# A change to a kernel

A Trainium2 kernel in raw Bass. Each change is traced through the code before it is run; then its result is given, and at the end why.

## The inputs

The reference program's inputs, by name, type and shape:

~~~text
x: float32 [8, 256, 256]
ctx_512: float32 [8, 1601, 64]
L0_xattn_Wq: float32 [2048, 256]
L0_xattn_w_kc_q: float32 [16, 128, 192]
L0_xattn_w_kc_kv: float32 [16, 128, 64]
L0_xattn_W_qr: float32 [16, 192, 64]
L0_xattn_W_kr: float32 [16, 64, 64]
L0_xattn_Wo: float32 [256, 2048]
L0_ffn_W_r: float32 [256, 1]
L0_ffn_b_r: float32 [1]
L0_ffn_W1: float32 [256, 1024]
L0_ffn_b1: float32 [1024]
L0_ffn_W2: float32 [1024, 256]
L0_ffn_b2: float32 [256]
L0_ffn_position_ids: int32 [4, 512]
L0_ffn_cache_position: int32 [512]
L1_xattn_Wq: float32 [256, 256]
L1_xattn_Wkv_expand: float32 [512, 64]
L1_xattn_Wout: float32 [256, 256]
L1_ffn_Wg: float32 [256, 8]
L1_ffn_W1: float32 [8, 256, 352]
L1_ffn_W3: float32 [8, 256, 352]
L1_ffn_W2: float32 [8, 352, 256]
L1_ffn_sw1: float32 [256, 352]
L1_ffn_sw3: float32 [256, 352]
L1_ffn_sw2: float32 [352, 256]
~~~

## The kernel

This version passes the check below. Parts that the changes do not touch are left out, as marked.

~~~python
from contextlib import ExitStack
import numpy as np
import concourse.bass as bass
from concourse import mybir
ALU = mybir.AluOpType
ACT = mybir.ActivationFunctionType
F32 = mybir.dt.float32
F16 = mybir.dt.float16
BF16 = mybir.dt.bfloat16
U32 = mybir.dt.uint32
AX = mybir.AxisListType
P = 128
BF_NP = mybir.dt.np(BF16)
B, S, D = 8, 256, 256
L = 1601
ST = S // P
NT = B * ST
# ... lines 18 to 21 left out
HALF = DCQ // 2
# ... lines 23 to 25 left out
REM = HALF - (P - HALF)
# ... lines 27 to 29 left out
SHIFT_ROWS = 16
# ... lines 31 to 52 left out
    link(nc.vector.scalar_tensor_tensor(out=tmp, in0=var, scalar=EPS, in1=tmp, op0=ALU.add, op1=ALU.mult))
    link(nc.vector.tensor_scalar(tmp, tmp, -0.5, 1.5, ALU.mult, ALU.add))
    link(nc.vector.tensor_tensor(rstd, rstd, tmp, ALU.mult))
def phase_weights(nc, ctx, t, keep):
    def sb(name, shape, dt=F32):
        return ctx.enter_context(nc.sbuf_tensor(name, shape, dt))
    def sem(name):
        return new_semaphore(nc, name)
# ... lines 61 to 71 left out
    w2 = sb("a_w2", [P, H0, DK * DCQ])
# ... lines 73 to 95 left out
    ident = sb("a_ident", [P, P])
# ... lines 97 to 106 left out
    m_scaled, stored = sem("m_scaled"), sem("a_stored")
# ... lines 108 to 119 left out
    with nc.Block() as block:
# ... lines 121 to 294 left out
        def _(dve):
            count = [0]
            def link(ins):
                count[0] += 1
                ins.then_inc(chain, 1)
                dve.wait_ge(chain, count[0])
# ... lines 301 to 320 left out
            def pieces(h, part):
                g, rows = h // 2, w2[:, h, :].rearrange("p (a k) -> p a k", k=HALF)
# ... lines 323 to 380 left out
    def sb(name, shape, dt=F32):
        return ctx.enter_context(nc.sbuf_tensor(name, shape, dt))
    def sem(name):
        return new_semaphore(nc, name)
# ... lines 385 to 419 left out
            def link(ins):
                count[0] += 1
                ins.then_inc(chain, 1)
                dve.wait_ge(chain, count[0])
# ... lines 424 to 467 left out
def phase_attention0(nc, ctx, t, keep):
    def sb(name, shape, dt=F32):
        return ctx.enter_context(nc.sbuf_tensor(name, shape, dt))
    def sem(name):
        return new_semaphore(nc, name)
# ... lines 473 to 498 left out
    psS = [ctx.enter_context(nc.psum_tensor(f"c_psS{i}", [P, 1024], F32)) for i in range(2)]
# ... lines 500 to 514 left out
    sent = [sem(f"sent{i}") for i in range(2)]
    zeroed = sem("c_zeroed")
# ... lines 517 to 529 left out
    def refill_scores(queue, b, g):
        c0, c1 = GROUPS[g][0] * P, min(GROUPS[g][1] * P, L)
        for part, whole in ((kk1, KK1), (kk2, KK2)):
            queue.dma_start(part[:, c0:c1], whole[:, bass.ds(b * L + c0, c1 - c0)]).then_inc(in_kk[g], 16)
# ... lines 534 to 537 left out
    with nc.Block() as block:
        @block.sync
        def _(sp):
# ... lines 541 to 555 left out
            sp.sem_inc(sent[0], 16)
            sp.sem_inc(sent[1], 16)
            def step(n, p, u, last=None, x=None):
# ... lines 559 to 598 left out
                sp.dma_start(t["acc_scr"][n], acc[u % 2][:]).then_inc(sent[u % 2], 16)
# ... lines 600 to 614 left out
            for u in range(2):
                sp.wait_ge(sent[u], 16 + 16 * (H0 // 2))
# ... lines 617 to 620 left out
            for u in range(2):
                sp.wait_ge(sent[u], 16 + 16 * (N // 2))
# ... lines 623 to 632 left out
        def _(pe):
# ... lines 634 to 708 left out
            pe.sem_inc(pv_done, 4)
# ... lines 710 to 772 left out
        def _(act):
            def q_high(p, slot):
                act.wait_ge(qk_full, p + 1)
                for u in range(2):
                    rows = slice(u * DC, (u + 1) * DC)
                    nc.scalar.activation(q1[slot + u][rows, :], psQ[rows, S:2 * S], ACT.Copy).then_inc(qh_done, 1)
            def q_other(p, slot):
                act.wait_ge(qh_done, 4 * p + 2)
                for u in range(2):
                    rows, other = slice(u * DC, (u + 1) * DC), slice((1 - u) * DC, (2 - u) * DC)
                    nc.scalar.activation(q1[slot + u][other, :], q1[slot + u][rows, :], ACT.Copy).then_inc(qh_done, 1)
            def shift_copy(n, slot):
                act.wait_ge(shift_full, n + 1)
                for st in range(ST):
                    last = nc.scalar.activation(q2[slot][0:2 * SHIFT_ROWS, st * P:(st + 1) * P],
                                                shiftT[st * 2 * SHIFT_ROWS:(st + 1) * 2 * SHIFT_ROWS, :], ACT.Copy)
                last.then_inc(shift_done, 1)
            def exp(n, g, slot):
# ... lines 791 to 796 left out
                nc.scalar.activation(prob[g][0:r, 0:w], psS[g % 2][0:r, 0:w], ACT.Exp, bias=keep["ln1024"][0:r, :],
                                     scale=exp_scale[slot][0:r, :]).then_inc(exp_done, 1)
# ... lines 799 to 802 left out
            act.sem_inc(exp_done, 2)
            act.sem_inc(pv_drained, 1)
# ... lines 805 to 810 left out
            with act.Fori(0, N // AHEAD) as j:
                for u in range(AHEAD):
# ... lines 813 to 823 left out
                    act.wait_ge(sent[u % 2], 16 * (2 * j + u // 2) + 16)
                    nc.scalar.activation(acc[u % 2][:].rearrange("p s w -> p (s w)"), psV[:, 0:ST * W],
                                         ACT.Copy).then_inc(pv_drained, 1)
        @block.vector
        def _(dve):
# ... lines 829 to 838 left out
            def add_first(p):
                dve.wait_ge(turnA, 3 * p + 3)
                nc.vector.tensor_tensor(roped[:, 0:2, :].rearrange("p e s -> p (e s)"), psQ[:],
                                        ropeB[:, 0:2, :].rearrange("p e s -> p (e s)"), ALU.add).then_inc(ropedA, 1)
            def turn_second(p):
                dve.wait_ge(qR_full, p + 1)
                for e in range(2):
                    rows, other = slice(e * REM, (e + 1) * REM), slice((1 - e) * REM, (2 - e) * REM)
# ... lines 847 to 851 left out
            def add_second(p):
                dve.wait_ge(turnR, 3 * p + 3)
                nc.vector.tensor_tensor(roped[:, 2, :], psQ[:, 0:S], ropeB[:, 2, :], ALU.add).then_inc(ropedR, 1)
            def q_low(p, slot):
                dve.wait_ge(qh_done, 4 * p + 2)
                for u in range(2):
                    rows = slice(u * DC, (u + 1) * DC)
# ... lines 859 to 884 left out
            for slot in range(AHEAD):
                nc.vector.memset(q2[slot][2 * SHIFT_ROWS:DC, :], 0.0).then_inc(zeroed, 1)
            dve.wait_ge(zeroed, AHEAD)
# ... lines 888 to 953 left out
def phase_project0(nc, ctx, t, keep, x):
    def sb(name, shape, dt=F32):
        return ctx.enter_context(nc.sbuf_tensor(name, shape, dt))
    def sem(name):
        return new_semaphore(nc, name)
# ... lines 959 to 961 left out
    ident = sb("d_ident", [P, P])
# ... lines 963 to 968 left out
    in_c = sem("d_in_c")
# ... lines 970 to 973 left out
    with nc.Block() as block:
# ... lines 975 to 987 left out
        def _(dve):
            def combine(b, u, j):
# ... lines 990 to 992 left out
                nc.vector.tensor_tensor(cs[u][:].rearrange("p s h d -> p h s d"), acc[u][:, :, :, 0:DC],
                                        acc[u][:, :, :, DC:2 * DC], ALU.add).then_inc(chain, 1)
                dve.wait_ge(chain, 4 * b + 2)
                dve.sem_inc(cs_read, 1)
# ... lines 997 to 1004 left out
                dve.sem_inc(cs_ready, 1)
            def add_rows(b):
                for s in range(ST):
                    dve.wait_ge(o_full, 2 * b + s + 3)
                    xt = x[:, bass.ds(2 * b + s, 1), :].rearrange("p o d -> p (o d)")
                    nc.vector.tensor_tensor(xt, xt, psO[s][:, 0:D], ALU.add).then_inc(o_done, 1)
            dve.sem_inc(cs_read, 2)
            dve.sem_inc(o_done, 2)
# ... lines 1013 to 1023 left out
        def _(pe):
            pe.wait_ge(in_c, 16)
            pe.wait_ge(keep["in_wvo"], 16)
            pe.sem_inc(t_full, 8)
            pe.sem_inc(o_full, 2)
# ... lines 1029 to 1048 left out
        def _(act):
            act.dma_start(ident[:], t["ident"]).then_inc(in_c, 16)
            act.dma_start(x[:], t["x"].rearrange("b (s p) d -> p (b s) d", p=P)).then_inc(in_x, 16)
            act.sem_inc(t_done, 4)
            with act.Fori(0, B // 2) as j:
                for u in range(2):
                    b = 2 * j + u
                    for s in range(ST):
                        for half in range(2):
# ... lines 1058 to 1060 left out
                            nc.scalar.activation(
                                cT[s][:, 4 * half:4 * half + 4, :].rearrange("p g c -> p (g c)"),
                                psT[2 * s + half][:], ACT.Copy).then_inc(t_done, 1)
class Norm:
    POOL_TILES = 3
    def __init__(self, nc, ctx, t, x, xn, xT, tag, banks):
        def sb(name, shape, dt=F32):
            return ctx.enter_context(nc.sbuf_tensor(tag + name, shape, dt))
        def sem(name):
            return new_semaphore(nc, tag + name)
        self.nc, self.t, self.x, self.xn, self.xT, self.banks = nc, t, x, xn, xT, banks
        self.ident = sb("n_ident", [P, P])
# ... lines 1073 to 1086 left out
    def sync(self, sp):
        sp.dma_start(self.ident[:], self.t["ident"]).then_inc(self.in_ident, 16)
# ... lines 1089 to 1091 left out
    def vector(self, dve):
        nc = self.nc
        count = [0]
        def link(ins):
            count[0] += 1
            ins.then_inc(self.chain, 1)
            dve.wait_ge(self.chain, count[0])
        link(nc.vector.memset(self.eps[:], EPS))
        layer_norm_stats(dve, nc, self.agg_done, self.x, self.stats, self.agg, NT)
        dve.sem_inc(self.var_ready, 1)
        dve.wait_ge(self.root_ready, 1)
        rstd_refined(nc, link, self.rstd[:], self.root[:], self.agg, self.tmp[:])
        dve.sem_inc(self.rstd_ready, 1)
# ... lines 1105 to 1130 left out
    def scalar_columns(self, act):
        nc = self.nc
        for g in range(NT // 2):
            act.wait_ge(self.full, g + 1)
            nc.scalar.activation(self.xT[:, :, 256 * g:256 * (g + 1)],
                                 self.banks[g % len(self.banks)][:].rearrange("p (c s) -> p c s", c=DK),
                                 ACT.Copy).then_inc(self.done, 1)
CAP = 64
DFF = 1024
FT = DFF // P
# ... lines 1141 to 1143 left out
OUT_OF_RANGE = 16384.0
def phase_ffn0(nc, ctx, t, x, xn, xT):
    def sb(name, shape, dt=F32):
        return ctx.enter_context(nc.sbuf_tensor("e_" + name, shape, dt))
    def sem(name):
        return new_semaphore(nc, "e_" + name)
# ... lines 1150 to 1159 left out
    w2 = sb("w2", [P, FT, D])
    rows = sb("rows", [P, NT * P])
# ... lines 1162 to 1166 left out
    slot = sb("slot", [P, NT])
    base = sb("base", [P, NT])
    gate = sb("gate", [P, NT])
# ... lines 1170 to 1176 left out
    in_c, in_w = sem("in_c"), sem("in_w")
# ... lines 1178 to 1181 left out
    h_full, h_done, y_full, y_done = sem("h_full"), sem("h_done"), sem("y_full"), sem("y_done")
# ... lines 1183 to 1185 left out
    with nc.Block() as block:
        @block.sync
        def _(sp):
            norm.sync(sp)
            sp.dma_start(upper[:], t["upper"]).then_inc(in_c, 16)
            sp.dma_start(iota[:], t["iota"]).then_inc(in_c, 16)
            sp.dma_start(base[:], t["cap_base"]).then_inc(in_c, 16)
            sp.dma_start(wr[:], t["L0_ffn_W_r"].rearrange("(c d) o -> d (c o)", d=P),
                         allow_slow_non_contiguous=True).then_inc(in_c, 16)
            sp.dma_start(br[:], t["L0_ffn_b_r"].partition_broadcast(P)).then_inc(in_c, 16)
            sp.dma_start(b1[:], t["L0_ffn_b1"].rearrange("(f p) -> p f", p=P),
                         allow_slow_non_contiguous=True).then_inc(in_w, 16)
            sp.dma_start(b2[:], t["L0_ffn_b2"].partition_broadcast(P)).then_inc(in_w, 16)
            sp.dma_start(w1[:], t["L0_ffn_W1"].rearrange("(c d) f -> d c f", d=P)).then_inc(in_w, 16)
            sp.dma_start(w2[:], t["L0_ffn_W2"].rearrange("(f p) d -> p f d", p=P)).then_inc(in_w, 16)
# ... lines 1201 to 1204 left out
        def _(dve):
            norm.vector(dve)
            count = [0]
            def link(ins):
                count[0] += 1
                ins.then_inc(chain, 1)
                dve.wait_ge(chain, count[0])
            link(nc.vector.memset(onesf[:], 1.0))
            link(nc.vector.memset(onesb[:], 1.0))
            dve.wait_ge(in_c, 80)
# ... lines 1215 to 1217 left out
            for k in range(NB):
                dve.wait_ge(r_full, k + 1)
                nc.vector.tensor_scalar(rows[:, k * 512:(k + 1) * 512], ps[k][:], br[:, 0:1], None,
                                        ALU.add).then_inc(r_done, 1)
# ... lines 1222 to 1251 left out
            for k in range(SEL_T + 1):
                if k < SEL_T:
                    dve.wait_ge(y_full, k + 1)
                    nc.vector.tensor_tensor(y[:, k, :], ps[k][:, 0:D], b2[:], ALU.add).then_inc(y_done, 1)
                for j in range(max(k - 1, 0) * TPS, k * TPS):
                    dve.wait_ge(b_full, j + 1)
                    nc.vector.scalar_tensor_tensor(out=x[:, j, :], in0=ps[4 + j % 4][:, 0:D],
                                                   scalar=gate[:, j:j + 1], in1=x[:, j, :],
                                                   op0=ALU.mult, op1=ALU.add).then_inc(b_done, 1)
        @block.tensor
        def _(pe):
            def put_back(j):
                pe.wait_ge(y_done, j // TPS + 1)
# ... lines 1265 to 1276 left out
            pe.wait_ge(in_c, 80)
# ... lines 1278 to 1301 left out
            pe.wait_ge(in_w, 64)
# ... lines 1303 to 1313 left out
            for k in range(SEL_T):
# ... lines 1315 to 1317 left out
                mm.then_inc(y_full, 1)
# ... lines 1319 to 1323 left out
        def _(act):
            norm.scalar_root(act)
            norm.scalar_columns(act)
            for g in range(NT // 4):
                act.wait_ge(pt_full, g + 1)
                nc.scalar.activation(pickT[:, 4 * g:4 * g + 4, :].rearrange("p j c -> p (j c)"), ps[4 + g][:],
                                     ACT.Copy).then_inc(pt_done, 1)
            act.wait_ge(in_w, 64)
# ... lines 1332 to 1341 left out
def phase_qkv1(nc, ctx, t, x, xn, xT, qT, kT, v, vm):
    def sb(name, shape, dt=F32):
        return ctx.enter_context(nc.sbuf_tensor("f_" + name, shape, dt))
    def sem(name):
        return new_semaphore(nc, "f_" + name)
# ... lines 1347 to 1355 left out
    in_c, in_wq = sem("in_c"), sem("in_wq")
# ... lines 1357 to 1360 left out
    with nc.Block() as block:
        @block.sync
        def _(sp):
            norm.sync(sp)
            sp.dma_start(wkv[:], t["L1_xattn_Wkv_expand"].rearrange("(c e) d -> e c d", e=P)).then_inc(in_c, 16)
            for b in range(B):
                sp.dma_start(c[:, b * ST:(b + 1) * ST, :],
                             t["ctx_512"][b, 0:S, :].rearrange("(s p) d -> p s d", p=P)).then_inc(in_c, 16)
# ... lines 1369 to 1376 left out
        def _(pe):
            pe.wait_ge(norm.in_ident, 16)
            pe.wait_ge(in_c, 16 * (1 + B))
# ... lines 1380 to 1423 left out
        def _(act):
            norm.scalar_root(act)
            act.wait_ge(a_full, 1)
            nc.scalar.activation(wkvT[:], psA[0][0:DC, :], ACT.Copy).then_inc(a_done, 1)
            for g in range(NQ):
                act.wait_ge(a_full, 2 + g)
                nc.scalar.activation(cT[:, g * 512:(g + 1) * 512], psA[(1 + g) % 3][0:DC, :],
                                     ACT.Copy).then_inc(a_done, 1)
            act.wait_ge(a_full, 2 + NQ)
            nc.scalar.activation(wqT[:].rearrange("p c e -> p (c e)"), psA[(1 + NQ) % 3][:],
                                 ACT.Copy).then_inc(a_done, 1)
            for e in range(DK):
                for g in range(NQ):
                    n = 2 + NQ + e * NQ + g
                    act.wait_ge(a_full, n + 1)
                    nc.scalar.activation(kT[:, e, g * 512:(g + 1) * 512], psA[n % 3][:],
                                         ACT.Copy).then_inc(a_done, 1)
# ... lines 1441 to 1454 left out
def phase_attention1(nc, ctx, t, x, qT, kT, v, vm):
    def sb(name, shape, dt=F32):
        return ctx.enter_context(nc.sbuf_tensor("g_" + name, shape, dt))
    def sem(name):
        return new_semaphore(nc, "g_" + name)
    ident = sb("ident", [P, P])
# ... lines 1461 to 1475 left out
    psS = [ctx.enter_context(nc.psum_tensor(f"g_psS{i}", [P, 1024], F32)) for i in range(2)]
# ... lines 1477 to 1479 left out
    in_c, wo_full, wo_done = sem("in_c"), sem("wo_full"), sem("wo_done")
# ... lines 1481 to 1505 left out
    with nc.Block() as block:
        @block.sync
        def _(sp):
            sp.dma_start(ident[:], t["ident"]).then_inc(in_c, 16)
            sp.dma_start(identb[:], t["identb"]).then_inc(in_c, 16)
            sp.dma_start(causal[:], t["causal"]).then_inc(in_c, 16)
            sp.dma_start(hmask[:], t["hmask"]).then_inc(in_c, 16)
            sp.dma_start(wo[:], t["L1_xattn_Wout"].rearrange("(c e) d -> e c d", e=P)).then_inc(in_c, 16)
            def queries(b, u):
                sp.dma_start(q[u][:], qT[:, :, bass.ds(b * S, S)]).then_inc(in_q[u], 16)
# ... lines 1516 to 1524 left out
        def _(pool):
# ... lines 1526 to 1536 left out
            pool.wait_ge(in_c, 80)
# ... lines 1538 to 1547 left out
        def _(pe):
            def scores(b, k, u):
                js, w, st = unit(k)
                hh = k // 3
                slot = psS[k % 2]
# ... lines 1553 to 1555 left out
                j0, step = js[0], js[1] - js[0]
                for i in range(2):
                    rows = slice(i * 64, (i + 1) * 64)
# ... lines 1559 to 1614 left out
            pe.wait_ge(in_c, 80)
# ... lines 1616 to 1620 left out
            pe.sem_inc(t_full, 1)
            pe.sem_inc(pv_done, 2)
# ... lines 1623 to 1647 left out
        def _(act):
# ... lines 1649 to 1660 left out
            def drain_t(b, k):
# ... lines 1662 to 1664 left out
                nc.scalar.activation(pT[k % 2][:, 1024 - ACT_COLS:], psT[:, 1024 - ACT_COLS:],
                                     ACT.Copy).then_inc(pt_act, 1)
            def copy_r(b, hh):
# ... lines 1668 to 1670 left out
                nc.scalar.activation(rT[:], psX[:, 0:S], ACT.Copy).then_inc(r_copied, 1)
            act.sem_inc(exp_done, 1)
            act.sem_inc(r_copied, 1)
# ... lines 1674 to 1688 left out
        def _(dve):
# ... lines 1690 to 1703 left out
            def reciprocals(b, hh):
# ... lines 1705 to 1708 left out
                nc.vector.tensor_copy(recx[:].rearrange("p s h w -> p (s h) w"),
                                      rec[:].unsqueeze(2).broadcast_to([P, ST * NH, HD])).then_inc(r_ready, 1)
# ... lines 1711 to 1715 left out
            def add(b):
                dve.wait_ge(p_full, b + 1)
                rows = x[:, bass.ds(b * ST, ST), :]
                nc.vector.tensor_tensor(rows, rows, psX[:].rearrange("p (s d) -> p s d", s=ST),
                                        ALU.add).then_inc(p_done, 1)
            dve.wait_ge(wo_full, 1)
            nc.vector.tensor_copy(woT[:].rearrange("p c e -> p (c e)"), psX[:]).then_inc(wo_done, 1)
            dve.sem_inc(pt_done, 1)
            dve.sem_inc(o_done, 1)
            dve.sem_inc(p_done, 1)
# ... lines 1726 to 1743 left out
            with dve.Fori(0, B // 2 - 1) as j:
                batch(2 * j + 1, 1)
                batch(2 * j + 2, 0)
            batch(B - 1, 1)
            normalise(B - 1, 1)
# ... lines 1749 to 1762 stand in the diff
    rank = sb("rank", [P, E1])
    ebase = sb("ebase", [P, E1])
    sw1 = sb("sw1", [P, DK, HID])
    sw3 = sb("sw3", [P, DK, HID])
    sw2 = sb("sw2", [P, FTN, D])
    w1 = [sb(f"w1_{i}", [P, DK, HID]) for i in range(2)]
# ... lines 1769 to 1779 stand in the diff
    tot = sb("tot", [P, NT])
    val = sb("val", [P, NT, E1])
    oh = sb("oh", [P, NT, E1])
    ohb = sb("ohb", [P, NT, E1], BF16)
    cum = sb("cum", [P, NT, E1])
# ... lines 1785 to 1813 stand in the diff
        sp.dma_start(d1[:], a1.rearrange("(c d) f -> d c f", d=P)).then_inc(s, 16)
        sp.dma_start(d3[:], a3.rearrange("(c d) f -> d c f", d=P)).then_inc(s, 16)
        sp.dma_start(d2[:, 0:2, :], a2[0:256, :].rearrange("(c f) d -> f c d", f=P)).then_inc(s, 16)
        sp.dma_start(d2[0:96, 2, :], a2[256:352, :]).then_inc(s, 16)
    with nc.Block() as block:
        @block.sync
        def _(sp):
            norm.sync(sp)
            sp.dma_start(ident[:], t["ident"]).then_inc(in_c, 16)
# ... lines 1823 to 1885 stand in the diff
                for f in ((0,), (1, 2))[part]:
                    f0, fw = FT1[f]
                    slot = psH[f]
                    pe.wait_ge(g_done, FTN * n + f + 1)
                    for k, a in enumerate((a1, a3)):
                        for c in range(DK):
                            mm = pe.matmul(slot[0:fw, k * CAP1:(k + 1) * CAP1], a[:, c, f0:f0 + fw],
                                           moving(c), start=(c == 0), stop=(c == DK - 1))
                    mm.then_inc(h_full, 1)
            def down(n, a2, u):
                for r in range(2):
                    if r == 0:
                        pe.wait_ge(g_done, FTN * n + 6)
                    pe.wait_ge(y_done, 2 * n + r + 1)
                    for f, (_, fw) in enumerate(FT1):
                        mm = pe.matmul(psY[r][:, 0:D], g[u][0:fw, f, r * P:(r + 1) * P], a2[0:fw, f, :],
                                       start=(f == 0), stop=(f == FTN - 1))
# ... lines 1903 to 1909 stand in the diff
                                   start=(c == 0), stop=(c == DK - 1))
            mm.then_inc(l_full, 1)
            pe.wait_ge(in_s, 64)
            def shared(n, i, last):
                moving = (lambda c: xT[:, c, i * CAP1:(i + 1) * CAP1] if isinstance(i, int) else
                          xT[:, c, bass.ds(i * CAP1, CAP1)])
                hidden(n, sw1, sw3, moving, 0)
                if last is not None:
# ... lines 1918 to 1929 stand in the diff
                pe.wait_ge(xt_done, e + 2)
                hidden(HEAD + e, w1[u], w3[u], lambda c: xt[u][:, c, :], 0)
                hidden(HEAD + e, w1[u], w3[u], lambda c: xt[u][:, c, :], 1)
# ... lines 1933 to 1943 left out
            mm.then_inc(cum_full, 1)
            with pe.Fori(1, HEAD // 2) as j:
                for u in range(2):
# ... lines 1947 to 1956 stand in the diff
                last = (n, sw2, n % 2)
            down(*last)
        @block.scalar
        def _(act):
            def silu(n, u, fs=(0, 1, 2)):
                for f in fs:
                    fw = FT1[f][1]
                    act.wait_ge(h_full, FTN * n + f + 1)
# ... lines 1965 to 1982 stand in the diff
            act.wait_ge(l_done, 2)
            nc.scalar.activation(ex[:], ex[:], ACT.Exp).then_inc(ex_ready, 1)
            with act.Fori(0, HEAD // 2) as j:
# ... lines 1986 to 2001 stand in the diff
            def link(ins):
                count[0] += 1
                ins.then_inc(chain, 1)
                dve.wait_ge(chain, count[0])
            def gated(n, u, fs=(0, 1, 2)):
                for f in fs:
                    fw = FT1[f][1]
                    dve.wait_ge(silu_done, FTN * n + f + 1)
                    nc.vector.tensor_tensor(g[u][0:fw, f, :], act_s[u][0:fw, f, :],
                                            psH[f][0:fw, CAP1:2 * CAP1], ALU.mult).then_inc(g_done, 1)
            def add_shared(n, i):
                for r in range(2):
# ... lines 2014 to 2024 stand in the diff
            link(nc.vector.tensor_reduce(top[:], logit[:], AX.X, ALU.max))
            nc.vector.tensor_tensor(ex[:], logit[:], top[:].unsqueeze(2).broadcast_to([P, NT, E1]),
                                    ALU.subtract).then_inc(l_done, 1)
            dve.wait_ge(ex_ready, 1)
            link(nc.vector.tensor_reduce(tot[:], ex[:], AX.X, ALU.add))
            link(nc.vector.tensor_reduce(top[:], ex[:], AX.X, ALU.max))
            link(nc.vector.tensor_tensor(val[:], ex[:], top[:].unsqueeze(2).broadcast_to([P, NT, E1]), ALU.is_ge))
            link(nc.vector.tensor_tensor(val[:], val[:], rank[:].unsqueeze(1).broadcast_to([P, NT, E1]), ALU.mult))
            link(nc.vector.tensor_reduce(pos[:], val[:], AX.X, ALU.max))
            link(nc.vector.tensor_tensor(oh[:], val[:], pos[:].unsqueeze(2).broadcast_to([P, NT, E1]),
# ... lines 2035 to 2041 stand in the diff
            gated(1, 1, (0,))
            add_shared(0, 0)
            gated(1, 1, (1, 2))
            dve.wait_ge(cum_full, 1)
            link(nc.vector.tensor_tensor(cum[:].rearrange("p t e -> p (t e)"), psR[:, 0:NT * E1],
                                         oh[:].rearrange("p t e -> p (t e)"), ALU.mult))
            link(nc.vector.tensor_reduce(pos[:], cum[:], AX.X, ALU.add))
            link(nc.vector.tensor_scalar(keepm[:], pos[:], CAP1 + 0.5, None, ALU.is_lt))
# ... lines 2050 to 2057 stand in the diff
            with dve.Fori(1, HEAD // 2) as j:
                for u in range(2):
                    n = 2 * j + u
                    gated(n, u, (0,))
# ... lines 2062 to 2092 stand in the diff
        e = np.arange(0, dim, 2, dtype=np.float32) / np.float32(dim)
        inv = (np.float32(1.0) / np.power(10000.0, e.astype(np.float64)).astype(np.float32)).astype(np.float32)
        f = (np.arange(length, dtype=np.float32)[:, None] * inv[None, :]).astype(np.float64)
        return (np.repeat(np.sin(f), 2, axis=1).astype(np.float32),
                np.repeat(np.cos(f), 2, axis=1).astype(np.float32))
    sin_q, cos_q = rope(S, DCQ)
    sin_k, cos_k = rope(L, DC)
    sq, cq = sin_q.T, cos_q.T
    def paired(low, high):
        own, k = np.arange(P) % HALF, P - HALF
        return np.concatenate([low[own], high[own], np.concatenate([low[k:], high[k:]])], axis=1)
    tabs = {
# ... lines 2105 to 2107 left out
    sgn = np.concatenate([-sin_k[:, :DC // 2], sin_k[:, DC // 2:]], axis=1)
    for name, tab in (("cosk", cos_k), ("sink", sgn)):
        full = np.zeros((LT * P, DC), np.float32)
        full[:L] = tab
        tabs[name] = full.reshape(LT, P, DC).transpose(1, 0, 2)
    tabs["ident"] = np.eye(P, dtype=np.float32)
    tabs["upper"] = np.triu(np.ones((P, P), np.float32)).astype(BF_NP)
    tabs["iota"] = np.broadcast_to(np.arange(P, dtype=np.float32), (P, P))
    first = np.repeat(np.arange(B, dtype=np.float32) % 2 * CAP - 1.0, ST)
    tabs["cap_base"] = np.broadcast_to(first, (P, NT))
    tabs["identb"] = np.eye(P, dtype=np.float32).astype(BF_NP)
# ... lines 2119 to 2124 stand in the diff
def build(nc, t):
    LIVE.clear()
    with ExitStack() as whole:
        def sb(ctx, name, shape, dt=F32):
            return ctx.enter_context(nc.sbuf_tensor(name, shape, dt))
        k_unscale = sb(whole, "k_unscale", [P, 1])
        kv = sb(whole, "kv", [P, B * LT * DC])[:]
# ... lines 2132 to 2134 left out
        layer0 = whole.enter_context(ExitStack())
# ... lines 2136 to 2161 left out
        with ExitStack() as ctx:
            phase_context(nc, ctx, t, keep)
        with ExitStack() as ctx:
# ... lines 2165 to 2171 stand in the diff
        with ExitStack() as ctx:
            phase_ffn0(nc, ctx, t, x, xn, xT)
        clear_semaphores(nc)
        with ExitStack() as layer1:
# ... lines 2176 to 2178 left out
            vm = [sb(layer1, f"vm{i}", [P, ST * HH, NH * VROW]) for i in range(2)]
            with ExitStack() as ctx:
                phase_qkv1(nc, ctx, t, x, xn, xT, qT, kT, v, vm)
# ... lines 2182 to 2188 stand in the diff
        "L1_ffn_W2", "L1_ffn_sw1", "L1_ffn_sw3", "L1_ffn_sw2"]
def kernel(**inputs):
    import numpy as _np
# ... lines 2192 to 2206 left out
~~~

## The check

Each version is built for the chip and then run in the instruction-level simulator with its race detector on. The run must end, and the outputs must be finite and agree with the reference within bounds. A version can fail by a data race, a semaphore race, a deadlock, NaN or inf, wrong values, a read of memory that it has not written, or a refusal by the build. The simulator fills memory that was never written with NaN and refuses most reads of bytes that still belong to an earlier tile.

## Change 1, to the kernel above

~~~diff
--- before.py
+++ after.py
@@ -1749,14 +1749,18 @@
             add(B - 1)
 E1, HID = 8, 352
 CAP1 = B * S // E1
+RW = D + 2
 FT1 = [(0, 128), (128, 128), (256, 96)]
-def phase_moe(nc, ctx, t, x, xn, xT):
+def phase_moe(nc, ctx, t, x, rows, xT):
     def sb(name, shape, dt=F32):
         return ctx.enter_context(nc.sbuf_tensor("m_" + name, shape, dt))
     def sem(name):
         return new_semaphore(nc, "m_" + name)
     FTN = len(FT1)
+    xn = rows[:, :, 0:D]
+    row_ids, row_gates = rows[:].bitcast(U32)[:, :, D:D + 1], rows[:, :, D + 1:D + 2]
     ident = sb("ident", [P, P])
+    token = sb("token", [P, NT], U32)
     upper = sb("upper", [P, P], BF16)
     onesb = sb("ones", [P, P], BF16)
     wg = sb("wg", [P, DK, E1])
@@ -1769,11 +1773,12 @@
     w3 = [sb(f"w3_{i}", [P, DK, HID]) for i in range(2)]
     w2 = [sb(f"w2_{i}", [P, FTN, D]) for i in range(2)]
     xt = [sb(f"xt{i}", [P, DK, CAP1]) for i in range(2)]
-    xd = [sb(f"xd{i}", [P, 2, D]) for i in range(2)]
+    xd = sb("xd", [P, E1, 2, RW])
     act_s = [sb(f"s{i}", [P, FTN, CAP1]) for i in range(2)]
     g = [sb(f"g{i}", [P, FTN, CAP1]) for i in range(2)]
     yo = [sb(f"yo{i}", [P, 2, D]) for i in range(2)]
-    zero = sb("zero", [P, NT * D // 4])
+    empty = sb("empty", [P, NT // 4, RW])
+    zero = sb("zero", [P, NT // 4 * D])
     logit = sb("logit", [P, NT, E1])
     top = sb("top", [P, NT])
     ex = sb("ex", [P, NT, E1])
@@ -1785,29 +1790,29 @@
     pos = sb("pos", [P, NT])
     ebs = sb("ebs", [P, NT])
     keepm = sb("keepm", [P, NT])
-    gate = sb("gate", [P, NT])
     slot = sb("slot", [P, NT])
     s_idx = sb("s_idx", [P, NT], U32)
-    g_idx = sb("g_idx", [P, NT], U32)
     back = sb("back", [P, NT, D])
     psR = ctx.enter_context(nc.psum_tensor("m_psR", [P, 512], F32))
     psH = [ctx.enter_context(nc.psum_tensor(f"m_psH{i}", [P, 512], F32)) for i in range(4)]
     psY = [ctx.enter_context(nc.psum_tensor(f"m_psY{i}", [P, 512], F32)) for i in range(2)]
     in_c, in_s, in_z = sem("in_c"), sem("in_s"), sem("in_z")
     in_w = [sem(f"in_w{i}") for i in range(2)]
-    in_xd = [sem(f"in_xd{i}") for i in range(2)]
+    in_xd = [sem(f"in_xd{e}") for e in range(E1)]
+    in_back = [sem(f"in_back{k}") for k in range(4)]
+    emptied, named, gates_ready = sem("emptied"), sem("named"), sem("gates_ready")
     zeroed, chain, const = sem("zeroed"), sem("chain"), sem("const")
     l_full, l_done, ex_ready = sem("l_full"), sem("l_done"), sem("ex_ready")
     oh_ready, cum_full, idx_ready = sem("oh_ready"), sem("cum_full"), sem("idx_ready")
-    scattered, gathered = sem("scattered"), sem("gathered")
+    scattered = sem("scattered")
     xt_full, xt_done = sem("xt_full"), sem("xt_done")
     h_full, silu_done, g_done = sem("h_full"), sem("silu_done"), sem("g_done")
     y_full, y_done = sem("y_full"), sem("y_done")
-    stored = [sem(f"stored{i}") for i in range(2)]
+    sent = [sem(f"m_sent{i}") for i in range(2)]
     out_sent = sem("out_sent")
     x_final = sem("x_final")
     NS = B * S // CAP1
-    HEAD = NS // 2
+    HEAD = 3 * NS // 4
     TAILS = [(HEAD + E1 + i, HEAD + i) for i in range(NS - HEAD)]
     norm = Norm(nc, ctx, t, x, xn, xT, "m_", psH)
     def load_ffn(sp, s, d1, d3, d2, a1, a3, a2):
@@ -1823,63 +1828,71 @@
             sp.dma_start(upper[:], t["upper"]).then_inc(in_c, 16)
             sp.dma_start(rank[:], t["rank"]).then_inc(in_c, 16)
             sp.dma_start(ebase[:], t["ebase"]).then_inc(in_c, 16)
+            sp.dma_start(token[:], t["token"]).then_inc(in_c, 16)
             sp.dma_start(wg[:], t["L1_ffn_Wg"].rearrange("(c d) e -> d c e", d=P)).then_inc(in_c, 16)
             load_ffn(sp, in_s, sw1, sw3, sw2, t["L1_ffn_sw1"], t["L1_ffn_sw3"], t["L1_ffn_sw2"])
-            sp.wait_ge(zeroed, 1)
+            sp.wait_ge(emptied, 2)
             for k in range(4):
                 sp.dma_start(t["xd_scr"].rearrange("(k p r) d -> k p (r d)", k=4, p=P)[k],
-                             zero[:]).then_inc(in_z, 16)
+                             empty[:].rearrange("p r d -> p (r d)")).then_inc(in_z, 16)
             def weights(e, u):
                 ap = [a[bass.ds(e, 1)].rearrange("o a b -> (o a) b")
                       for a in (t["L1_ffn_W1"], t["L1_ffn_W3"], t["L1_ffn_W2"])]
                 load_ffn(sp, in_w[u], w1[u], w3[u], w2[u], *ap)
-            for u in range(2):
-                sp.sem_inc(stored[u], 16)
             weights(0, 0)
             weights(1, 1)
+            sp.wait_ge(zeroed, 1)
+            for k in range(4):
+                sp.dma_start(t["routed_scr"].rearrange("(k p r) d -> k p (r d)", k=4, p=P)[k],
+                             zero[:]).then_inc(in_z, 16)
             sp.wait_ge(scattered, 16 * NT)
-            for u in range(2):
-                sp.dma_start(xd[u][:], t["xd_scr"][u * CAP1:(u + 1) * CAP1, :].rearrange("(c p) d -> p c d", p=P)
-                             ).then_inc(in_xd[u], 16)
-            with sp.Fori(0, E1 // 2) as j:
+            for e in range(E1):
+                sp.dma_start(xd[:, e], t["xd_scr"][e * CAP1:(e + 1) * CAP1, :].rearrange("(c p) d -> p c d", p=P)
+                             ).then_inc(in_xd[e], 16)
+            with sp.Fori(0, E1 // 2 - 1) as j:
                 for u in range(2):
                     e = 2 * j + u
                     sp.wait_ge(y_full, 2 * (HEAD + e) + 2)
-                    weights((e + 2) % E1, u)
-                    sp.dma_start(xd[u][:], t["xd_scr"][bass.ds(((e + 2) % E1) * CAP1, CAP1), :]
-                                 .rearrange("(c p) d -> p c d", p=P)).then_inc(in_xd[u], 16)
-                    sp.wait_ge(y_done, 2 * (HEAD + e) + 4)
-                    sp.dma_start(t["oe_scr"][bass.ds(e * CAP1, CAP1), :].rearrange("(c p) d -> p c d", p=P),
-                                 yo[u][:]).then_inc(stored[u], 16)
+                    weights(e + 2, u)
             for u in range(2):
-                sp.wait_ge(in_w[u], 64 * (E1 // 2 + 1))
-                sp.wait_ge(in_xd[u], 16 * (E1 // 2 + 1))
-                sp.wait_ge(stored[u], 16 + 16 * (E1 // 2))
-            for j in range(NT // 4):
-                sp.wait_ge(x_final, 4 * j + 4)
-                sp.dma_start(t["out"].rearrange("b (s p) d -> p (b s) d", p=P)[:, 4 * j:4 * j + 4, :],
-                             x[:, 4 * j:4 * j + 4, :]).then_inc(out_sent, 16)
-            sp.wait_ge(out_sent, 16 * (NT // 4))
+                sp.wait_ge(sent[u], 32 * (E1 // 2))
+            for k in range(4):
+                rows_k = slice(k * NT // 4, (k + 1) * NT // 4)
+                sp.dma_start(back[:, rows_k, :],
+                             t["routed_scr"].rearrange("(j p) d -> p j d", p=P)[:, rows_k, :]).then_inc(in_back[k], 16)
+            for k in range(4):
+                rows_k = slice(k * NT // 4, (k + 1) * NT // 4)
+                sp.wait_ge(x_final, k + 1)
+                sp.dma_start(t["out"].rearrange("b (s p) d -> p (b s) d", p=P)[:, rows_k, :],
+                             x[:, rows_k, :]).then_inc(out_sent, 16)
+            for u in range(2):
+                sp.wait_ge(in_w[u], 64 * (E1 // 2))
+            sp.wait_ge(out_sent, 64)
         @block.gpsimd
         def _(pool):
+            nc.gpsimd.memset(empty[:], 0.0).then_inc(emptied, 1)
             nc.gpsimd.memset(zero[:], 0.0).then_inc(zeroed, 1)
+            pool.wait_ge(emptied, 1)
+            nc.gpsimd.memset(empty[:].bitcast(U32)[:, :, D:D + 1], int(OUT_OF_RANGE)).then_inc(emptied, 1)
             norm.gpsimd(pool)
-            pool.wait_ge(in_z, 64)
+            pool.wait_ge(in_z, 128)
+            pool.wait_ge(named, 1)
+            pool.wait_ge(gates_ready, 1)
             pool.wait_ge(idx_ready, 1)
             norm.wait_rows(pool)
             for j in range(NT):
                 nc.gpsimd.indirect_dma_start(
                     out=t["xd_scr"], out_offset=bass.IndirectOffsetOnAxis(ap=s_idx[:, j:j + 1], axis=0),
-                    in_=xn[:, j, :], in_offset=None, bounds_check=E1 * CAP1 - 1, oob_is_err=False
+                    in_=rows[:, j, :], in_offset=None, bounds_check=E1 * CAP1 - 1, oob_is_err=False
                 ).then_inc(scattered, 16)
-            for u in range(2):
-                pool.wait_ge(stored[u], 16 + 16 * (E1 // 2))
-            for j in range(NT):
-                nc.gpsimd.indirect_dma_start(
-                    out=back[:, j, :], out_offset=None, in_=t["oe_scr"],
-                    in_offset=bass.IndirectOffsetOnAxis(ap=g_idx[:, j:j + 1], axis=0),
-                    bounds_check=E1 * CAP1 - 1, oob_is_err=False).then_inc(gathered, 16)
-            pool.wait_ge(gathered, 16 * NT)
+            for e in range(E1):
+                for r in range(2):
+                    pool.wait_ge(y_done, 2 * (HEAD + e) + r + 3)
+                    nc.gpsimd.indirect_dma_start(
+                        out=t["routed_scr"],
+                        out_offset=bass.IndirectOffsetOnAxis(ap=xd[:].bitcast(U32)[:, e, r, D:D + 1], axis=0),
+                        in_=yo[e % 2][:, r, :], in_offset=None, bounds_check=B * S - 1, oob_is_err=False
+                    ).then_inc(sent[e % 2], 16)
         @block.tensor
         def _(pe):
             def hidden(n, a1, a3, moving, part):
@@ -1903,7 +1916,7 @@
                     mm.then_inc(y_full, 1)
             norm.tensor(pe)
             norm.wait_columns(pe)
-            pe.wait_ge(in_c, 80)
+            pe.wait_ge(in_c, 96)
             for j in range(NT):
                 for c in range(DK):
                     mm = pe.matmul(psR[:, j * E1:(j + 1) * E1], xT[:, c, j * P:(j + 1) * P], wg[:, c, :],
@@ -1918,12 +1931,12 @@
                     down(*last)
                 hidden(n, sw1, sw3, moving, 1)
             def own(e, j, u, last):
-                pe.wait_ge(in_xd[u], 16 * j + 16)
+                pe.wait_ge(in_xd[e], 16)
                 pe.wait_ge(xt_done, e + 1)
                 for c in range(DK):
                     for r in range(2):
                         mm = pe.transpose(psH[3][:, c * 256 + r * P:c * 256 + (r + 1) * P],
-                                          xd[u][:, r, c * P:(c + 1) * P], ident[:])
+                                          xd[:, e, r, c * P:(c + 1) * P], ident[:])
                 mm.then_inc(xt_full, 1)
                 down(*last)
                 pe.wait_ge(in_w[u], 64 * j + 64)
@@ -1947,10 +1960,8 @@
                     n = 2 * j + u
                     shared(n, n, (n - 1, sw2, 1 - u))
             own(0, 0, 0, (HEAD - 1, sw2, 1))
-            with pe.Fori(0, E1 // 2 - 1) as j:
-                own(2 * j + 1, j, 1, (HEAD + 2 * j, w2[0], 0))
-                own(2 * j + 2, j + 1, 0, (HEAD + 2 * j + 1, w2[1], 1))
-            own(E1 - 1, E1 // 2 - 1, 1, (HEAD + E1 - 2, w2[0], 0))
+            for e in range(1, E1):
+                own(e, e // 2, e % 2, (HEAD + e - 1, w2[(e - 1) % 2], (e - 1) % 2))
             last = (HEAD + E1 - 1, w2[1], 1)
             for n, i in TAILS:
                 shared(n, i, last)
@@ -1965,18 +1976,10 @@
                     act.wait_ge(g_done, FTN * n + f + 1)
                     nc.scalar.activation(act_s[u][0:fw, f, :], psH[f][0:fw, 0:CAP1], ACT.Silu
                                          ).then_inc(silu_done, 1)
-            def copy_out(e, j, u):
-                for r in range(2):
-                    if r == 0:
-                        act.wait_ge(stored[u], 16 * j + 16)
-                    act.wait_ge(y_full, 2 * (HEAD + e) + r + 1)
-                    nc.scalar.activation(yo[u][:, r, :], psY[r][:, 0:D], ACT.Copy).then_inc(y_done, 1)
-            def own(e, u, last=None):
+            def own(e, u):
                 act.wait_ge(xt_full, e + 1)
                 nc.scalar.activation(xt[u][:].rearrange("p c s -> p (c s)"), psH[3][:],
                                      ACT.Copy).then_inc(xt_done, 1)
-                if last is not None:
-                    copy_out(*last)
                 silu(HEAD + e, u)
             norm.scalar_root(act)
             norm.scalar_columns(act)
@@ -1986,16 +1989,11 @@
                 for u in range(2):
                     silu(2 * j + u, u)
             act.sem_inc(xt_done, 1)
-            own(0, 0)
-            with act.Fori(0, E1 // 2 - 1) as j:
-                own(2 * j + 1, 1, (2 * j, j, 0))
-                own(2 * j + 2, 0, (2 * j + 1, j, 1))
-            own(E1 - 1, 1, (E1 - 2, E1 // 2 - 1, 0))
-            for k, (n, _) in enumerate(TAILS):
-                silu(n, n % 2, (0,))
-                if k == 0:
-                    copy_out(E1 - 1, E1 // 2 - 1, 1)
-                silu(n, n % 2, (1, 2))
+            with act.Fori(0, E1 // 2) as j:
+                for u in range(2):
+                    own(2 * j + u, u)
+            for n, _ in TAILS:
+                silu(n, n % 2)
         @block.vector
         def _(dve):
             count = [0]
@@ -2014,11 +2012,19 @@
                     dve.wait_ge(y_full, 2 * n + r + 1)
                     row = x[:, bass.ds(2 * i + r, 1), :].rearrange("p o d -> p (o d)")
                     nc.vector.tensor_tensor(row, row, psY[r][:, 0:D], ALU.add).then_inc(y_done, 1)
+            def weigh(e):
+                for r in range(2):
+                    if r == 0 and e >= 2:
+                        dve.wait_ge(sent[e % 2], 32 * (e // 2))
+                    dve.wait_ge(y_full, 2 * (HEAD + e) + r + 1)
+                    nc.vector.tensor_scalar(yo[e % 2][:, r, :], psY[r][:, 0:D], xd[:, e, r, D + 1:D + 2], None,
+                                            ALU.mult).then_inc(y_done, 1)
             norm.vector(dve)
             nc.vector.memset(onesb[:], 1.0).then_inc(const, 1)
             dve.sem_inc(g_done, FTN)
             dve.sem_inc(y_done, 2)
-            dve.wait_ge(in_c, 80)
+            dve.wait_ge(in_c, 96)
+            nc.vector.tensor_copy(row_ids, token[:].unsqueeze(2)).then_inc(named, 1)
             dve.wait_ge(l_full, 1)
             nc.vector.tensor_copy(logit[:].rearrange("p t e -> p (t e)"), psR[:, 0:NT * E1]).then_inc(l_done, 1)
             dve.wait_ge(l_done, 1)
@@ -2035,7 +2041,8 @@
                                          ALU.is_equal))
             nc.vector.tensor_copy(ohb[:], oh[:]).then_inc(oh_ready, 1)
             link(nc.vector.reciprocal(tot[:], tot[:]))
-            link(nc.vector.tensor_tensor(gate[:], tot[:], top[:], ALU.mult))
+            nc.vector.tensor_tensor(row_gates, tot[:].unsqueeze(2), top[:].unsqueeze(2),
+                                    ALU.mult).then_inc(gates_ready, 1)
             link(nc.vector.tensor_tensor(val[:], oh[:], ebase[:].unsqueeze(1).broadcast_to([P, NT, E1]), ALU.mult))
             link(nc.vector.tensor_reduce(ebs[:], val[:], AX.X, ALU.add))
             gated(0, 0)
@@ -2050,8 +2057,6 @@
             link(nc.vector.scalar_tensor_tensor(out=slot[:], in0=pos[:], scalar=-1.0, in1=ebs[:],
                                                 op0=ALU.add, op1=ALU.add))
             link(nc.vector.tensor_tensor(slot[:], slot[:], keepm[:], ALU.mult))
-            link(nc.vector.tensor_copy(g_idx[:], slot[:]))
-            link(nc.vector.tensor_tensor(gate[:], gate[:], keepm[:], ALU.mult))
             link(nc.vector.tensor_scalar(keepm[:], keepm[:], -OUT_OF_RANGE, OUT_OF_RANGE, ALU.mult, ALU.add))
             link(nc.vector.tensor_tensor(slot[:], slot[:], keepm[:], ALU.add))
             nc.vector.tensor_copy(s_idx[:], slot[:]).then_inc(idx_ready, 1)
@@ -2062,31 +2067,33 @@
                     add_shared(n - 1, n - 1)
                     gated(n, u, (1, 2))
             add_shared(HEAD - 1, HEAD - 1)
-            with dve.Fori(0, E1 // 2) as j:
-                for u in range(2):
-                    gated(HEAD + 2 * j + u, u)
-            def add_own(j0, j1):
-                for j in range(j0, j1):
-                    nc.vector.scalar_tensor_tensor(out=x[:, j, :], in0=back[:, j, :], scalar=gate[:, j:j + 1],
-                                                   in1=x[:, j, :], op0=ALU.mult, op1=ALU.add).then_inc(x_final, 1)
+            for e in range(E1):
+                if e > 0:
+                    weigh(e - 1)
+                gated(HEAD + e, e % 2)
             for k, (n, i) in enumerate(TAILS):
                 gated(n, n % 2, (0,))
-                if k > 0:
+                if k == 0:
+                    weigh(E1 - 1)
+                else:
                     add_shared(n - 1, i - 1)
                 gated(n, n % 2, (1, 2))
-            dve.wait_ge(gathered, 16 * NT)
             dve.wait_ge(y_done, 2 * n + 2)
-            add_own(0, NT - 4)
-            add_shared(n, i)
-            dve.wait_ge(y_done, 2 * n + 4)
-            add_own(NT - 4, NT)
+            for k in range(4):
+                rows_k = slice(k * NT // 4, (k + 1) * NT // 4)
+                if k == 3:
+                    add_shared(n, i)
+                    dve.wait_ge(y_done, 2 * n + 4)
+                dve.wait_ge(in_back[k], 16)
+                nc.vector.tensor_tensor(x[:, rows_k, :], x[:, rows_k, :], back[:, rows_k, :],
+                                        ALU.add).then_inc(x_final, 1)
 SCRATCH = {
     "w2_scr": (NP0, P, DK * PQ),
     "m_scr": (NP0, P, PQ),
     "wvo_scr": (P, H0 // 2, D),
     "acc_scr": (B * H0, P, ST, 2 * DC + 1),
-    "xd_scr": (E1 * CAP1, D),
-    "oe_scr": (E1 * CAP1, D),
+    "xd_scr": (E1 * CAP1, RW),
+    "routed_scr": (B * S, D),
 }
 def tables():
     def rope(length, dim):
@@ -2119,6 +2126,7 @@
     tabs["causal"] = np.where(np.tril(np.ones((P, P), bool)), 0.0, MASKED).astype(np.float32).astype(BF_NP)
     tabs["hmask"] = np.tile(np.repeat(np.eye(NH // 2, dtype=np.float32), HD, axis=0), (2, 1))
     tabs["rank"] = np.broadcast_to(np.arange(E1, 0, -1, dtype=np.float32), (P, E1))
+    tabs["token"] = np.arange(B * S, dtype=np.uint32).reshape(NT, P).T
     tabs["ebase"] = np.broadcast_to(np.arange(E1, dtype=np.float32) * CAP1, (P, E1))
     tabs["ident16"] = np.eye(P, dtype=np.float16)
     return {k: np.ascontiguousarray(v) for k, v in tabs.items()}
@@ -2165,7 +2173,8 @@
             phase_attention0(nc, ctx, t, keep)
         layer0.close()
         x = sb(whole, "x_rows", [P, NT, D])
-        xn = sb(whole, "xn_rows", [P, NT, D])
+        rows = sb(whole, "xn_rows", [P, NT, RW])
+        xn = rows[:, :, 0:D]
         xT = sb(whole, "xT_rows", [P, DK, B * S])
         with ExitStack() as ctx:
             phase_project0(nc, ctx, t, keep, x)
@@ -2182,7 +2191,7 @@
             with ExitStack() as ctx:
                 phase_attention1(nc, ctx, t, x, qT, kT, v, vm)
         with ExitStack() as ctx:
-            phase_moe(nc, ctx, t, x, xn, xT)
+            phase_moe(nc, ctx, t, x, rows, xT)
 _INS = ["x", "ctx_512", "L0_xattn_Wq", "L0_xattn_w_kc_q", "L0_xattn_w_kc_kv", "L0_xattn_W_qr", "L0_xattn_W_kr",
         "L0_xattn_Wo", "L0_ffn_W_r", "L0_ffn_b_r", "L0_ffn_W1", "L0_ffn_b1", "L0_ffn_W2", "L0_ffn_b2",
         "L1_xattn_Wq", "L1_xattn_Wkv_expand", "L1_xattn_Wout", "L1_ffn_Wg", "L1_ffn_W1", "L1_ffn_W3",
~~~

### Trace

1. Hunks in order.
 - RW = D+2 = 258; `phase_moe` takes `rows`, with `xn`, `row_ids`, `row_gates` as views; new `token`.
 - `xd` becomes [P, 8, 2, 258]; `empty` [P, 4, 258] is added; `gate` and `g_idx` go.
 - Semaphores: `in_xd[8]`, `in_back[4]`, `emptied`, `named`, `gates_ready`, `sent[2]`; HEAD goes from 4 to 6.
 - SP: token load, fills of `xd_scr` and `routed_scr`, eight `xd` loads, weights loop of 3 trips, `back` loads, output in 4 parts.
 - Pool: memsets, scatter of `rows`, 16 scatters of `yo` into `routed_scr`.
 - PE: `in_c` 96, `own` unrolled. ACT: `copy_out` removed. DVE: `weigh`, token copy, gates, final add.
 - Scratch, the token table, and `xn_rows` widened for earlier phases.

2. Sizes. NT=16, CAP1=256, NS=8, HEAD=6, TAILS = [(14,6),(15,7)]. `xd` takes 8·2·258·4 = 16512 bytes against 4096 before. `empty` takes 4128, `rows` adds 128, `token` 64, with 128 removed. Net growth is about 16.6 KB per partition.
 Visible phase total in bytes: x 16384, rows 16512, xT 16384. Weights: sw1 and sw3 2816 each, sw2 3072, doubled sets 17408, together 26112. xt 4096, xd 16512, act_s 6144, g 6144, yo 4096, empty 4128, zero 4096, back 16384. Small tiles are near 5 KB. That is about 142 KB. `kv` is [P, 8·LT·DC] with L=1601, so LT=13; if DC is 32 or 64, it takes 13 or 26 KB. `kv` is whole-scoped. The total stays below 208 KiB on these lines; the norm tiles are unseen but small.

3. `in_c` count: ident, upper, rank, ebase, token, wg make six DMAs, 96. PE and DVE both wait 96. Closed.

4. `emptied`: Pool memset of `empty` gives 1, Pool waits 1, then the id column is memset as U32 to 16384, giving 2. SP waits 2. The id memset follows a real semaphore wait, as the Trainium skill's GPSIMD page asks. `in_z` receives 4 from `xd_scr` fills and 4 from `routed_scr`, 128; Pool waits 128. The `xd_scr` view: 2048 rows = 4·128·4, `k p (r d)` is 1032 wide, matching `empty`. `routed_scr`: 2048 rows, 1024 wide, matching `zero`. Is the integer 16384 stored as integer bits? The view is U32 and the value an int, so memset writes integer 16384, above bounds_check 2047. Dropped.

5. Who orders `rows` columns D and D+1? DVE copies `token` into `row_ids`, u32 to u32; values to 2047 are exact through fp32. Output [P,16,1], input unsqueeze(2) [P,16,1]. `named` becomes 1. `row_gates` is written after `link` on reciprocal; `top` was linked earlier. `gates_ready` becomes 1. Pool waits both. Do the columns hit the `xn` writes by the norm? The norm writes `xn` at 0:D, disjoint elements. `token[:, j]` = j·128+p from `reshape(NT,P).T`, matching `out` and x: x holds row (b s) = j, partition p. Correct.
 Does the table reach the chip under "token"? The visible table code is generic and `t["token"]` is used as the others are; dtype derivation is in left-out lines.

6. `xn` widened stride in other phases. `xn = rows[:, :, 0:D]` is now an AP, passed to Norm, `phase_ffn0`, `phase_qkv1`. Previously `xn` was a handle and code might write `xn[:, j, :]`; an AP accepts the same indexing, as `kv` passed as `[:]` shows for a whole tensor. Would `self.xn[:]` flattened by rearrange "p t d -> p (t d)" break? Those lines are left out. `rows[:].bitcast(U32)` on the handle's AP is the same element size.
 In `phase_moe`, `x[:, rows_k, :]` uses plain slices. The local `rows` parameter in `phase_moe` is read by Pool only; SP and DVE use `rows_k`. In DVE no function assigns `rows`. In `build`, `rows` is new; no conflict with `phase_ffn0`'s own tile "e_rows".

7. Scatter: `rows[:, j, :]` is 258 wide, `xd_scr` row is 258. `scattered` 16·16 = 256; SP waits 256. Then eight loads, one semaphore each: 16. `xd[:, e]` is [P,2,258], destination of matching shape. PE `own` waits `in_xd[e]` 16. Who else reads `xd`? DVE `weigh(e)` reads the gate column as a scalar, having waited `y_full`. PE's transposes waited `in_xd[e]`, and `y_full` for n = HEAD+e follows in PE order with further hops. Pool reads ids after `y_done`, incremented by DVE after that. Ordered transitively.

8. PE order for e. `own(0,0,0,(5,sw2,1))`; `own(1,0,1,(6,w2[0],0))`; `own(2,1,0,(7,w2[1],1))`; `own(7,3,1,(12,w2[0],0))`; then last (13,w2[1],1) in TAILS. Old e=1..7 order gives identical values. `in_w[u]` wait is 64j+64: j=3 wants 256. SP: initial loads 64, then 3 trips each 64, 256. The final SP wait is 256. Each refill waits `y_full` ≥ 2(6+e)+2, so expert e's down is finished. e=0: 14; y_full counts n=0..6, 2 each = 14. Correct; w1 reads ended earlier on the in-order PE. `sw2` for `shared` remains untouched. With HEAD=6, PE loops j in 1..2 for n=2..5, DVE Fori(1,3), ACT Fori(0,3); all are parametric.
 u parity: HEAD+e has parity e, since 6 is even. `gated(HEAD+e, e%2)` matches act_s[u].

9. `y_done` protocol. DVE starts at 2. PE `down(n)` r waits 2n+r+1. All `y_done` increments are now DVE's, in order: 2 per n. For n=6, r=0 PE waits 13: initial 2 + 2·5 + 1, which means `add_shared(4)` both and 5's r=0 done. psY[0] is free. Pool waits 2(6+e)+r+3: e=0,r=0: 15 = 2+12+1, exact. e=7,r=1: 30. `weigh(7)` r=1 is increment 2+26+... n=13: 2+2·13+2 = 30. Correct.
 DVE final `y_done` ≥ 2n+2 with n=15: 32 = 2+2·15, all through n=14. Then `add_shared(15)` gives 34; wait 34. Correct.

10. Deadlock between DVE `weigh` and gated. DVE e=1: `weigh(0)` then `gated(7)`. PE `own(1)`: transposes, `down(6)`, then hidden(7). `down(6)` waits `g_done` FTN·6+6 = 24: initial 3 + 21 through n=6. `gated(6)` ran before `weigh(0)`. Good. PE transposes for e=1 into psH[3] wait `xt_done` 2: ACT's initial 1 + own(0). Good. ACT `own(1)` overwrites xt[1]; for e=2, overwriting xt[0] waits `xt_full` 3, issued after hidden(6) on PE. Good.
 ACT silu waits `g_done` FTN·n+f+1, so act_s from n-1 only; act_s[u] reuse at n-2 holds. psH[f] is written by PE after `g_done`, unchanged.
 Tail: `gated(14, f=0)`, then `weigh(7)`, then f 1,2. PE `shared(14)`: hidden part 0, down(13), part 1. down(13) waits `g_done` 3·13+6 = 45 = 3+42, before. For n=15, `add_shared(14, i-1=6)`: TAILS entry i=7. Correct. Final `add_shared(15,7)` touches rows 14,15, in chunk k=3 (12..15). Rows 12,13 belong to `add_shared(14,6)`, covered by the 32 wait.

11. `yo` reuse. `weigh(e)` e≥2 waits `sent[u]` ≥ 32·(e//2): e=2: 32, both scatters of e=0; e=7: 96. Could two in-flight scatters make partial values? Full total 32 needs every increment of both; the next use's scatter cannot issue before `weigh`. For e=7: 96 is total through e=5. SP waits 128 per u, the total. But `y_done` then: Pool e=0 scatter waits `y_done`, no cycle with DVE since Pool needs only earlier `weigh`. Pool must first finish issuing the first scatter set; `idx_ready` precedes. Does pool use of `sent` 2 r steps without registers matter? Static.

12. `routed_scr` writes: each token is kept at most once, so scatter rows are unique; empties are 16384 and dropped. Unscattered tokens keep zero from `in_z` 128. SP reads `back` after both `sent` totals; those scatters follow the zero fill. `s_idx` for dropped tokens is 16384: slot·0 + 16384. Kept: slot. Empty row gate 0 gives zero anyhow. Bounds check 2047 matches.
 The indirect offset AP `xd[:].bitcast(U32)[:, e, r, D:D+1]` is [P,1]. The DMA moved raw bits as F32, so ids survive as denormals. PE transposes skip column D. Is an id column denormal flagged? DVE copies u32 into a u32 view, not float. `yo` as source [P,256] matches the D-wide row.
 Is the scratch order among the two scatters of one e disjoint in rows? Yes, by unique ids.

13. Final add: `back` chunk k waits `in_back[k]` 16. x chunk 0 is final since DVE-ordered adds completed at `y_done` 32. Output waits `x_final` k+1 and DVE increments in order. `out_sent` 64. SP issues all four `back` loads before output waits, no cycle. Same-engine read of x rows 14,15 is closed by wait 34.
 DVE `weigh` PSUM input with an SBUF scalar is legal. `xd` scalar start partition is 0.

14. Semaphore total: old names 2+2+1 leave; new 8+4+3+2. That adds 12, with the 256 on the core, of which some are reserved, and `clear_semaphores` mid-kernel; earlier phases share it. `new_semaphore` is left out, and the name `m_sent` avoids `sent0`. Names `in_xd` gain the m_ prefix; `m_m_sent0` is distinct. No exhaustion is shown.

15. Weighing. The riskiest new access is Pool's read of ids in `xd` with `yo` data, closed by `y_done` ≥ 2(HEAD+e)+r+3, whose increments all come from DVE in order. Remaining doubt sits in left-out uses of `xn` as a view and in semaphore supply. The forecast is a pass.

Verdict before the run: it passes the check (chance of passing: 77 in 100).

### Result

The version passed the check. It also gave the right result on a Trainium2 chip.

## Why change 1 passed

A near version deadlocked:

~~~text
DeadlockException: Deadlock detected!
simulate(): machine quiescent with 10 timeline(s) still parked — deadlock:
  The program has branches, so an instruction said to be still to come may never run.
  Core 0: SP is stuck at I-6134 (EventSemaphore, just before kernel.py:1861): m_m_sent0 (Sem175) is 128 and must be >= 160. Everything found on this core that adds to it has run; PL I-6269 (DMACopy, kernel.py:1891) is the last in program order.
  Core 0: ACT is stuck at I-7331 (EventSemaphore, just after kernel.py:1977): barrier_Pool_Activation_PE_DVE_SP_release (Sem97) is 0 and must be >= 1. PL I-7340 (EventSemaphore) would add 4, but comes 1 instruction after I-7339, where PL is stuck.
[cut]
~~~

From that version to this one:

~~~diff
--- before.py
+++ after.py
@@ -1856,5 +1856,5 @@
                     weights(e + 2, u)
             for u in range(2):
-                sp.wait_ge(sent[u], 32 * (E1 // 2) + 32)
+                sp.wait_ge(sent[u], 32 * (E1 // 2))
             for k in range(4):
                 rows_k = slice(k * NT // 4, (k + 1) * NT // 4)
~~~

The version most easily breaks where routed results come back through DRAM. SP may read `routed_scr` into `back` only after all 16 Pool scatters have landed, and its wait must not ask for more than they supply.

Each scatter ends in `.then_inc(sent[e % 2], 16)`. Each parity has four experts with two scatters each, so the total is 4 · 2 · 16 = 128. The line `sp.wait_ge(sent[u], 32 * (E1 // 2))` waits for exactly 128. The removed `stored` had a head start of 16 from `sp.sem_inc(stored[u], 16)`, but `sent` has none. A value below the total would let the read of `routed_scr` start before the last scatter landed (not run).

The near version waits for `32 * (E1 // 2) + 32`, which is 160. Its message reads "m_m_sent0 (Sem175) is 128 and must be >= 160" and says that everything found that adds to it has run. SP is therefore parked before the `back` loads. DVE's `in_back[k]` waits then likely never end; ACT already stands at the closing barrier.

Reuse of `yo` is held by `dve.wait_ge(sent[e % 2], 32 * (e // 2))`: 32, 64 and 96 are the totals through the previous expert of that parity.

The deciding rule, that a wait cannot pass the sum of its increments, comes from the code and the message. That the full count means landed data comes from the Trainium skill's DMA page.

The trace in hindsight. The forecast was right. Step 11 decided it: it found that SP's 128 per parity is the total and that 32 and 96 match the earlier scatters. Steps 9 and 10 recount correctly (`y_done` 15, 30, 32, 34; `g_done` 24 and 45).

Step 6 has one false statement: "is read by Pool only". The parameter `rows` also builds `xn`, `row_ids` and `row_gates` at the head of `phase_moe`, and DVE writes through the last two. The finding is unaffected. Step 4 also overstates the Trainium skill's GPSIMD page: that page asks for a wait when a Pool instruction reads partitions that a different core wrote, while both memsets of `empty` only write, and each core covers the same partitions in both. The wait is in the code all the same.

Step 2's small tiles and norm tiles, step 5's table dtype, step 6's uses of `xn` as a view and step 14's semaphore supply rested on left-out lines or estimates. The pass settles these for the build and check, and the chip run gave the right result.

To carry over. When a change moves scatters to new completion semaphores and drops an initial increment, sum every increment by parity and compare it with each reuse wait and the final wait. Where that wait alone orders the read, the final wait must equal the full total before the scattered DRAM is read.
